# A change to a kernel

A Trainium2 kernel in raw Bass. Each change is traced through the code before it is run; then its result is given, and at the end why.

## The inputs

From the reference program:

~~~python
kernel_name = 'mk_dlrm_tower_d1_rec_r8_53da0d'
~~~

The reference program's inputs, by name, type and shape:

~~~text
dense_ctx: float32 [512, 16]
ids: int32 [512, 32]
tbl_0: float32 [1250, 32]
tbl_1: float32 [1250, 32]
tbl_2: float32 [125000, 32]
tbl_3: float32 [1250, 32]
tbl_4: float32 [12500, 32]
tbl_5: float32 [1250, 32]
tbl_6: float32 [1000, 32]
tbl_7: float32 [12500, 32]
tbl_8: float32 [12500, 32]
tbl_9: float32 [1250, 32]
tbl_10: float32 [1000, 32]
tbl_11: float32 [125000, 32]
tbl_12: float32 [12500, 32]
tbl_13: float32 [1250, 32]
tbl_14: float32 [1250, 32]
tbl_15: float32 [125000, 32]
tbl_16: float32 [125000, 32]
tbl_17: float32 [1000, 32]
tbl_18: float32 [1250, 32]
tbl_19: float32 [1250, 32]
tbl_20: float32 [1000, 32]
tbl_21: float32 [1000, 32]
tbl_22: float32 [1000, 32]
tbl_23: float32 [1000, 32]
tbl_24: float32 [12500, 32]
tbl_25: float32 [1000, 32]
tbl_26: float32 [1250, 32]
tbl_27: float32 [1000, 32]
tbl_28: float32 [1250, 32]
tbl_29: float32 [1250, 32]
tbl_30: float32 [1250, 32]
tbl_31: float32 [1000, 32]
W_top1: float32 [272, 512]
b_top1: float32 [512]
W_top2: float32 [512, 256]
b_top2: float32 [256]
W_top3: float32 [256, 1]
L0_rec_W0: float32 [1024, 128]
L0_rec_W1: float32 [4096, 128]
~~~

## The kernel

This version passes the check below.

~~~python
import concourse.bass as bass
from concourse import mybir
from contextlib import ExitStack
P = 128
F = 32
D = 32
C = 128
HALF = F // 2
QTR = F // 4
ROT = QTR // 2
EXT = QTR + ROT
QPAIRS = QTR * ROT
OWN = 2 * QPAIRS
PAIRS = OWN + QTR * QTR
Q = P // D
BB = P // Q
UB = 8
UNITS = BB // UB
GB = 4
QUARTER_OF_BLOCK = [0, 2, 1, 3]
BANK = 512
EMB_RING = 2
def build(nc, ids, tables, W0, W1, W_top1, b_top1, W_top2, b_top2, W_top3, dense, identity, out, scratch, scratch_q):
    fp32, i32 = mybir.dt.float32, mybir.dt.int32
    ALU, ACT = mybir.AluOpType, mybir.ActivationFunctionType
    B = ids.shape[0]
    TILES = B // P
    NX = dense.shape[1]
    H1, H2 = W_top1.shape[1], W_top2.shape[1]
    M1, M2 = H1 // P, H2 // P
    ctx = ExitStack()
    with ctx:
        def sb(name, shape, dt=fp32):
            return ctx.enter_context(nc.sbuf_tensor(name, shape, dt))
        def sem(name):
            return ctx.enter_context(nc.semaphore(name))
        def view(handle, offset, dims, part=None):
            whole = handle[tuple(slice(None) for _ in handle.shape)] if part is None else \
                handle[(slice(*part),) + tuple(slice(None) for _ in handle.shape[1:])]
            return bass.AP(whole.tensor, whole.offset + offset, [list(whole.ap[0])] + dims)
        idx = sb("idx", [P, TILES, F], i32)
        emb = sb("emb", [P, EMB_RING, F * D])
        ET = sb("ET", [P, 4, EXT, BB])
        z = sb("z", [P, 2, UB, 2 * PAIRS])
        z2 = sb("z2", [P, 2, UB, 2 * F])
        E = sb("E", [P, 2, UB, Q * F])
        T = sb("T", [P, 4 * HALF * P])
        TX, TOWN, TSG = 0, 2 * HALF * P, 3 * HALF * P
        VX = sb("VX", [P, 2, HALF, C])
        VO = sb("VO", [P, HALF, C])
        VS = sb("VS", [P, QTR, C])
        W0g = sb("W0g", [P, QTR, C])
        w1 = sb("w1", [P, F, C])
        w0T = sb("w0T", [P, F * F])
        w0x = sb("w0x", [P, 2, HALF, HALF])
        w0xq = sb("w0xq", [P, 2, 2, QTR, QTR])
        w0sym = sb("w0sym", [P, 4, QTR, EXT])
        w0pair = sb("w0pair", [P, 2, PAIRS])
        corrX = sb("corrX", [P, 2, 2, HALF, C])
        corrO = sb("corrO", [P, 2, HALF, C])
        corrS = sb("corrS", [P, QTR, C])
        ident = sb("ident", [P, P])
        dense_in = sb("dense_in", [P, TILES, NX])
        denseT = sb("denseT", [NX, B])
        wt3 = sb("wt3", [P, M2])
        bt1 = sb("bt1", [P, M1])
        bt2 = sb("bt2", [P, M2])
        x = sb("x", [P, 2, P])
        xd = sb("xd", [NX, P])
        yrow = sb("yrow", [1, B])
        w0 = view(corrX, 0, [[C, F * F // P], [1, C]])
        mlp_room = [0, 2 * M1, 3 * M1, 3 * M1 + M1 * M2, 4 * M1 + M1 * M2, 4 * M1 + M1 * M2 + M2]
        wt1, wt1d, wt2, h1, h2 = (w1[:, lo:hi, :] for lo, hi in zip(mlp_room, mlp_room[1:]))
        wt1 = wt1.rearrange("p (k m) c -> p k (m c)", k=2)
        wt1d = wt1d[0:NX, :, :].rearrange("p m c -> p (m c)")
        wt2 = wt2.rearrange("p (k m) c -> p k (m c)", k=M1)
        cross = T
        cross_q = view(corrX, 2 * HALF * C, [[1, 2 * QTR * C]])
        def bank(name):
            return ctx.enter_context(nc.psum_tensor(name, [P, BANK], fp32))
        pair_ps = [[bank(f"pair{s}_{c}") for c in range(2)] for s in range(2)]
        sg_ps = [bank(f"sg_{c}") for c in range(2)]
        acc_ps = bank("acc")
        hid_ps = bank("hid")
        setup_ps = [pair_ps[0][0], pair_ps[0][1], pair_ps[1][0], pair_ps[1][1], sg_ps[0], sg_ps[1]]
        def x_copy(s, c, col):
            return (view(T, TX + s * HALF * P + col, [[1, GB * Q], [P, HALF]], (0, PAIRS)),
                    view(pair_ps[s][c], (1 - s) * HALF, [[F, GB * Q], [1, HALF]], (0, PAIRS)))
        def own_copy(s, c, col):
            return (view(T, TOWN + col, [[1, GB * Q], [P, HALF]], (s * OWN, (s + 1) * OWN)),
                    view(pair_ps[s][c], s * HALF, [[F, GB * Q], [1, HALF]], (0, OWN)))
        def sg_copy(g, part, c, col):
            return (view(T, TSG + g * QTR * P + col, [[1, GB * Q], [P, QTR]], (64 * part, 64 * part + 64)),
                    view(sg_ps[c], part * QTR, [[HALF, GB * Q], [1, QTR]], (64 * g, 64 * g + 64)))
        ids_loaded = sem("ids_loaded")
        w0_loaded = sem("w0_loaded")
        ident_loaded = sem("ident_loaded")
        w1_loaded = [sem(f"w1_loaded{n}") for n in range(F * C // BANK)]
        dense_loaded = sem("dense_loaded")
        w0g_loaded = sem("w0g_loaded")
        mlp_loaded = sem("mlp_loaded")
        gathered = [sem(f"gathered{i}") for i in range(EMB_RING)]
        setup_mm = sem("setup_mm")
        setup_act = sem("setup_act")
        setup_dve = sem("setup_dve")
        w0x_ready = sem("w0x_ready")
        w0sym_ready = sem("w0sym_ready")
        w0pair_ready = sem("w0pair_ready")
        corr_zero = sem("corr_zero")
        w0pair_zero = sem("w0pair_zero")
        E_zero = sem("E_zero")
        quarters_stored = [sem(f"quarters_stored{s}") for s in range(2)]
        half_stored = [sem(f"half_stored{s}") for s in range(2)]
        corrX_loaded = [sem(f"corrX_loaded{s}") for s in range(2)]
        corrO_loaded = sem("corrO_loaded")
        v_x = sem("v_x")
        v_own = sem("v_own")
        v_squares = sem("v_squares")
        et_ready = sem("et_ready")
        z_ready = sem("z_ready")
        e_ready = sem("e_ready")
        t_formed = sem("t_formed")
        t_act = sem("t_act")
        t_dve = sem("t_dve")
        acc_ready = sem("acc_ready")
        x_ready = sem("x_ready")
        h1_mm = sem("h1_mm")
        h1_ready = sem("h1_ready")
        h2_mm = sem("h2_mm")
        h2_ready = sem("h2_ready")
        y_mm = sem("y_mm")
        y_ready = sem("y_ready")
        y_stored = sem("y_stored")
        WPB = BANK // C
        N_W0T = F * F // BANK
        N_CROSS = N_W0T
        QUARTER_BANKS = QTR // WPB
        CROSS_BANKS = QUARTER_BANKS + 2 * HALF // WPB
        N_X = N_CROSS + 2 * CROSS_BANKS
        N_OWN = N_X + 2 * HALF // WPB
        N_SQ = N_OWN + HALF // WPB
        N_DENSE = N_SQ + QTR // WPB
        N_SETUP = N_DENSE + 1
        def act_banks(n):
            return n if n > 1 else n + 1
        def cross_bank(s, r, w):
            return N_CROSS + s * CROSS_BANKS + r * (HALF // WPB) + w
        def quarter_bank(s, w):
            return cross_bank(s, 2, w)
        MLP_LOADS = 6
        STORES_QUARTER, STORES_HALF = 3, 8
        LOADS_QUARTER, LOADS_HALF = 3, 8
        block = ctx.enter_context(nc.Block())
        @block.sync
        def _(sp):
            sp.dma_start(w0[:, :, :], W0.rearrange("(t p) c -> p t c", p=P)).then_inc(w0_loaded, 16)
            sp.dma_start(ident[:, :], identity).then_inc(ident_loaded, 16)
            sp.dma_start(idx[:, :, :], ids.rearrange("(t p) f -> p t f", p=P)).then_inc(ids_loaded, 16)
            for n in range(F // WPB):
                sp.dma_start(w1[:, n * WPB:(n + 1) * WPB, :],
                             W1.rearrange("(h m) j -> m h j", m=C)[:, n * WPB:(n + 1) * WPB, :]).then_inc(w1_loaded[n], 16)
            for t in range(TILES):
                sp.dma_start(dense_in[:, t, :],
                             dense[t * P:(t + 1) * P, :].rearrange("(q b) n -> b q n", q=Q)).then_inc(dense_loaded, 16)
            for j, quarter in enumerate(QUARTER_OF_BLOCK):
                sp.dma_start(W0g[32 * j:32 * j + F, :, :],
                             W0.rearrange("(f h) c -> f h c", h=F)[:, quarter * QTR:(quarter + 1) * QTR, :])\
                  .then_inc(w0g_loaded, 16)
            def store(dst, src, stored):
                sp.dma_start(dst.rearrange("w o t j -> (o t) w j"), src).then_inc(stored, 16)
            def store_quarters(s):
                sp.wait_ge(setup_act, act_banks(quarter_bank(s, QUARTER_BANKS - 1)))
                for u in range(2):
                    cells, done = scratch_q[2 * s + u], quarters_stored[s]
                    src = cross_q[u * 64:(u + 1) * 64, s * QTR * C:(s + 1) * QTR * C].rearrange("p (w j) -> p w j", j=C)
                    store(cells[0:QTR, 0:QTR, :, :], src, done)
                    store(cells[QTR:EXT, 0:QTR, :, :], src[:, 0:ROT, :], done)
                    store(cells[0:QTR, QTR:EXT, :, :], src[0:ROT * QTR, :, :], done)
            def store_half(s):
                for r in range(2):
                    sp.wait_ge(setup_act, act_banks(cross_bank(s, r, HALF // WPB - 1)))
                    cells, done = scratch[s], half_stored[s]
                    src = cross[:, (s * 2 + r) * HALF * C:(s * 2 + r + 1) * HALF * C].rearrange("p (w j) -> p w j", j=C)
                    o = r * EXT
                    for u in range(2):
                        store(cells[u * EXT:u * EXT + QTR, o:o + QTR, :, :], src[:, u * QTR:(u + 1) * QTR, :], done)
                    own = src[:, r * QTR:(r + 1) * QTR, :]
                    store(cells[o + QTR:o + EXT, o:o + QTR, :, :], own[:, 0:ROT, :], done)
                    store(cells[o:o + QTR, o + QTR:o + EXT, :, :], own[0:ROT * HALF, :, :], done)
            def load_rotations(dst, row, cells, off, so, sw, width, loaded):
                for which, step, rotations in ((0, so, ROT), (1, sw, ROT - 1)):
                    sp.dma_start(dst[row:row + rotations * QTR, which, :, :].rearrange("r t j -> r (t j)"),
                                 bass.AP(cells.tensor, off + step, [[step, rotations], [so + sw, QTR], [1, width]]))\
                      .then_inc(loaded, 16)
            def load_quarter(g):
                so, sw = QTR * C, EXT * QTR * C
                cells = scratch_q[g][:, :, :, :]
                other = (1 - g % 2) * QTR
                load_rotations(corrO[:, :, other:other + QTR, :], g * QPAIRS, cells, 0, so, sw, QTR * C, corrO_loaded)
                row = 32 * QUARTER_OF_BLOCK[g + 1 - 2 * (g % 2)] + g * QTR
                sp.dma_start(corrS[row:row + QTR, :, :].rearrange("r t j -> r (t j)"),
                             bass.AP(cells.tensor, 0, [[so + sw, QTR], [1, QTR * C]])).then_inc(corrO_loaded, 16)
            def load_half(s):
                so, sw = HALF * C, 2 * EXT * HALF * C
                cells = scratch[s][:, :, :, :]
                for u in range(2):
                    load_rotations(corrX[:, s, :, :, :], u * QPAIRS, cells, u * EXT * (so + sw), so, sw, HALF * C,
                                   corrX_loaded[s])
                for which, step_p, step_q in ((0, sw, so), (1, so, sw)):
                    sp.dma_start(corrX[OWN:PAIRS, s, which, :, :].rearrange("r t j -> r (t j)"),
                                 bass.AP(cells.tensor, EXT * step_q, [[step_p, QTR], [step_q, QTR], [1, HALF * C]]))\
                      .then_inc(corrX_loaded[s], 16)
                for v in range(2):
                    row = 32 * QUARTER_OF_BLOCK[2 * (1 - s) + v] + s * HALF
                    sp.dma_start(corrS[row:row + HALF, :, :].rearrange("r t j -> r (t j)"),
                                 bass.AP(cells.tensor, v * QTR * C, [[EXT * (so + sw), 2], [so + sw, QTR], [1, QTR * C]]))\
                      .then_inc(corrX_loaded[s], 16)
            store_half(0)
            store_quarters(0)
            store_half(1)
            store_quarters(1)
            sp.wait_ge(gathered[0], 16 * F)
            sp.wait_ge(corr_zero, 3)
            sp.wait_ge(half_stored[0], 16 * STORES_HALF)
            load_half(0)
            sp.wait_ge(quarters_stored[0], 16 * 2 * STORES_QUARTER)
            load_quarter(0)
            load_quarter(1)
            sp.wait_ge(quarters_stored[1], 16 * 2 * STORES_QUARTER)
            load_quarter(2)
            load_quarter(3)
            sp.wait_ge(half_stored[1], 16 * STORES_HALF)
            load_half(1)
            sp.wait_ge(setup_mm, N_SETUP)
            sp.dma_start(wt1[:, :, :], W_top1[0:2 * C, :].rearrange("(k p) n -> p k n", p=P)).then_inc(mlp_loaded, 16)
            sp.dma_start(wt1d[:, :], W_top1[2 * C:2 * C + NX, :]).then_inc(mlp_loaded, 16)
            sp.dma_start(wt2[:, :, :], W_top2.rearrange("(k p) n -> p k n", p=P)).then_inc(mlp_loaded, 16)
            sp.dma_start(wt3[:, :], W_top3).then_inc(mlp_loaded, 16)
            sp.dma_start(bt1[:, :], b_top1).then_inc(mlp_loaded, 16)
            sp.dma_start(bt2[:, :], b_top2).then_inc(mlp_loaded, 16)
            sp.wait_ge(y_ready, TILES)
            sp.dma_start(out.rearrange("b o -> o b"), yrow[0:1, :]).then_inc(y_stored, 16)
            sp.wait_ge(y_stored, 16)
        @block.gpsimd
        def _(pool):
            pool.wait_ge(ids_loaded, 16)
            for t in range(TILES):
                if t >= EMB_RING:
                    pool.wait_ge(et_ready, t - EMB_RING + 1)
                for f in range(F):
                    pool.indirect_dma_start(
                        out=emb[:, t % EMB_RING, f * D:(f + 1) * D], out_offset=None, in_=tables[f][:, :],
                        in_offset=bass.IndirectOffsetOnAxis(ap=idx[:, t, f:f + 1], axis=0),
                    ).then_inc(gathered[t % EMB_RING], 16)
        @block.scalar
        def _(act):
            def setup_copy(n, dst, rows=P):
                act.wait_ge(setup_mm, n + 1)
                nc.scalar.copy(dst, setup_ps[n % 6][0:rows, :]).then_inc(setup_act, 1)
            def spread(u, ring):
                for q in range(Q):
                    lo, hi = q * D, (q + 1) * D
                    nc.scalar.copy(view(E, ring * UB * Q * F + q * F, [[Q * F, UB], [QTR, 4], [1, QTR]], (lo, hi)),
                                   view(ET, u * UB, [[1, UB], [EXT * BB, 4], [BB, QTR]], (lo, hi)))
                nc.scalar.copy(view(z2, ring * UB * 2 * F + F, [[2 * F, UB], [QTR, 4], [1, QTR]]),
                               view(ET, u * UB, [[1, UB], [EXT * BB, 4], [BB, QTR]])).then_inc(e_ready, 1)
            def empty(u, c, group):
                col = (u * UB + c * GB) * Q
                act.wait_ge(t_formed, group)
                for part in range(2):
                    nc.scalar.copy(*sg_copy(0, part, c, col))
                nc.scalar.copy(*own_copy(0, c, col))
                nc.scalar.copy(*x_copy(0, c, col)).then_inc(t_act, 1)
            def mlp_input(t):
                act.wait_ge(acc_ready, t + 1)
                nc.scalar.copy(xd[:, :], denseT[:, bass.ts(t, P)])
                nc.scalar.copy(x[:, :, :], acc_ps[:, 0:2 * P].rearrange("p (k b) -> p k b", k=2)).then_inc(x_ready, 1)
            def mlp_hidden1(t):
                act.wait_ge(h1_mm, t + 1)
                for m in range(M1):
                    last = nc.scalar.activation(h1[:, m, :], hid_ps[:, m * P:(m + 1) * P], ACT.Relu, bias=bt1[:, m:m + 1])
                last.then_inc(h1_ready, 1)
            def mlp_hidden2(t):
                act.wait_ge(h2_mm, t + 1)
                for m in range(M2):
                    last = nc.scalar.activation(h2[:, m, :], hid_ps[:, m * P:(m + 1) * P], ACT.Relu, bias=bt2[:, m:m + 1])
                last.then_inc(h2_ready, 1)
            def mlp_output(t):
                act.wait_ge(y_mm, t + 1)
                nc.scalar.copy(yrow[0:1, bass.ts(t, P)].rearrange("o (q b) -> o b q", q=Q),
                               hid_ps[0:1, 0:P].rearrange("o (b q) -> o b q", q=Q)).then_inc(y_ready, 1)
            def tile(t, first):
                act.wait_ge(et_ready, t + 1)
                for u in range(UNITS):
                    if not (first and u < 2):
                        act.wait_ge(t_formed, 2 * (t * UNITS + u) - 2)
                    spread(u, u % 2)
                    if first and u == 1:
                        for s in range(2):
                            act.wait_ge(half_stored[s], 16 * STORES_HALF)
                    if not first:
                        if u == 1:
                            mlp_input(t - 1)
                        if u == 3:
                            mlp_hidden1(t - 1)
                    if u >= 1:
                        for c in range(2):
                            empty(u - 1, c, 2 * (t * UNITS + u - 1) + c + 1)
                for c in range(2):
                    empty(UNITS - 1, c, 2 * (t * UNITS + UNITS - 1) + c + 1)
                if not first:
                    mlp_hidden2(t - 1)
                    mlp_output(t - 1)
            setup_copy(0, w0T[:, 0:BANK])
            for s in range(2):
                for r in range(2):
                    for w in range(HALF // WPB):
                        setup_copy(cross_bank(s, r, w), view(cross, (s * 2 + r) * HALF * C + w * BANK, [[1, BANK]]))
                for w in range(QUARTER_BANKS):
                    setup_copy(quarter_bank(s, w), cross_q[:, s * QTR * C + w * BANK:s * QTR * C + (w + 1) * BANK])
            for n in range(N_X, N_OWN):
                setup_copy(n, view(VX, (n - N_X) * BANK, [[1, BANK]]))
            for n in range(N_OWN, N_SQ):
                setup_copy(n, view(VO, (n - N_OWN) * BANK, [[1, BANK]]))
            for n in range(N_SQ, N_DENSE):
                setup_copy(n, view(VS, (n - N_SQ) * BANK, [[1, BANK]]))
            setup_copy(N_DENSE, denseT[:, :], NX)
            act.wait_ge(E_zero, 1)
            tile(0, True)
            act.wait_ge(mlp_loaded, 16 * MLP_LOADS)
            with act.Fori(1, TILES) as t:
                tile(t, False)
            mlp_input(TILES - 1)
            mlp_hidden1(TILES - 1)
            mlp_hidden2(TILES - 1)
            mlp_output(TILES - 1)
        @block.vector
        def _(dve):
            def correct_x(s):
                dve.wait_ge(corrX_loaded[s], 16 * LOADS_HALF)
                for which in range(2):
                    v = VX[0:PAIRS, s, :, :]
                    nc.vector.tensor_tensor(v, v, corrX[0:PAIRS, s, which, :, :], ALU.add).then_inc(v_x, 1)
                    dve.wait_ge(v_x, 2 * s + which + 1)
            def correct_own():
                dve.wait_ge(corrO_loaded, 16 * 4 * LOADS_QUARTER)
                for which in range(2):
                    nc.vector.tensor_tensor(VO[:, :, :], VO[:, :, :], corrO[:, which, :, :], ALU.add).then_inc(v_own, 1)
                    dve.wait_ge(v_own, which + 1)
            def transpose_tile(t, slot, gathers):
                dve.wait_ge(gathered[slot], gathers)
                for g in range(4):
                    nc.vector.transpose(view(ET, g * EXT * BB, [[1, QTR * BB]]), emb[:, slot, g * QTR * D:(g + 1) * QTR * D])
                    last = nc.vector.transpose(view(ET, (g * EXT + QTR) * BB, [[1, ROT * BB]]),
                                               emb[:, slot, g * QTR * D:(g * QTR + ROT) * D])
                last.then_inc(et_ready, 1)
                dve.wait_ge(et_ready, t + 1)
            def products(u, ring):
                o, zo = u * UB, ring * UB * 2 * PAIRS
                for g in range(4):
                    nc.vector.tensor_tensor(
                        view(z, zo + g // 2 * PAIRS + g % 2 * QPAIRS, [[2 * PAIRS, UB], [QTR, ROT], [1, QTR]]),
                        view(ET, g * EXT * BB + o, [[1, UB], [0, ROT], [BB, QTR]]),
                        view(ET, g * EXT * BB + BB + o, [[1, UB], [BB, ROT], [BB, QTR]]), ALU.mult)
                for s in range(2):
                    nc.vector.tensor_tensor(
                        view(z, zo + s * PAIRS + OWN, [[2 * PAIRS, UB], [QTR, QTR], [1, QTR]]),
                        view(ET, 2 * s * EXT * BB + o, [[1, UB], [BB, QTR], [0, QTR]]),
                        view(ET, (2 * s + 1) * EXT * BB + o, [[1, UB], [0, QTR], [BB, QTR]]), ALU.mult)
                e = view(ET, o, [[1, UB], [EXT * BB, 4], [BB, QTR]])
                nc.vector.tensor_tensor(view(z2, ring * UB * 2 * F, [[2 * F, UB], [QTR, 4], [1, QTR]]),
                                        e, e, ALU.mult).then_inc(z_ready, 1)
            def empty(u, c, group):
                col = (u * UB + c * GB) * Q
                dve.wait_ge(t_formed, group)
                for part in range(2):
                    nc.vector.tensor_copy(*sg_copy(1, part, c, col))
                nc.vector.tensor_copy(*own_copy(1, c, col))
                nc.vector.tensor_copy(*x_copy(1, c, col)).then_inc(t_dve, 1)
            def tile(t, slot, gathers, first):
                if not first:
                    dve.wait_ge(e_ready, t * UNITS)
                transpose_tile(t, slot, gathers)
                for u in range(UNITS):
                    if not (first and u < 2):
                        dve.wait_ge(t_formed, 2 * (t * UNITS + u) - 2)
                    products(u, u % 2)
                    if first and u == 1:
                        for s in range(2):
                            dve.wait_ge(half_stored[s], 16 * STORES_HALF)
                    if u >= 1:
                        for c in range(2):
                            empty(u - 1, c, 2 * (t * UNITS + u - 1) + c + 1)
                if first:
                    dve.wait_ge(setup_act, act_banks(N_SETUP - 1))
                    correct_x(0)
                for c in range(2):
                    empty(UNITS - 1, c, 2 * (t * UNITS + UNITS - 1) + c + 1)
                if first:
                    correct_own()
                    correct_x(1)
                    nc.vector.tensor_tensor(VS[:, :, :], VS[:, :, :], corrS[:, :, :], ALU.add).then_inc(v_squares, 1)
            nc.vector.memset(w0pair[:, :, :], 0.0).then_inc(w0pair_zero, 1)
            nc.vector.memset(E[:, :, :, :], 0.0).then_inc(E_zero, 1)
            dve.wait_ge(setup_mm, 2)
            nc.vector.tensor_copy(w0T[:, BANK:2 * BANK], setup_ps[1][:, :]).then_inc(setup_dve, 1)
            dve.wait_ge(setup_act, 1)
            dve.wait_ge(setup_dve, 1)
            for s in range(2):
                nc.vector.tensor_tensor(w0x[:, s, :, :],
                                        view(w0T, s * HALF * F + (1 - s) * HALF, [[F, HALF], [1, HALF]]),
                                        view(w0T, (1 - s) * HALF * F + s * HALF, [[1, HALF], [F, HALF]]), ALU.add)
            for u in range(2):
                last = nc.vector.tensor_tensor(
                    view(w0xq, u * QTR * QTR, [[2 * QTR * QTR, 2], [QTR, QTR], [1, QTR]]),
                    view(w0T, u * QTR * F + (1 - u) * QTR, [[HALF * (F + 1), 2], [F, QTR], [1, QTR]]),
                    view(w0T, (1 - u) * QTR * F + u * QTR, [[HALF * (F + 1), 2], [1, QTR], [F, QTR]]), ALU.add)
            last.then_inc(w0x_ready, 1)
            for q0, q1 in ((0, QTR), (QTR, EXT)):
                last = nc.vector.tensor_tensor(
                    view(w0sym, q0, [[QTR * EXT, 4], [EXT, QTR], [1, q1 - q0]]),
                    view(w0T, 0, [[QTR * (F + 1), 4], [F, QTR], [1, q1 - q0]]),
                    view(w0T, 0, [[QTR * (F + 1), 4], [1, QTR], [F, q1 - q0]]), ALU.add)
            last.then_inc(w0sym_ready, 1)
            dve.wait_ge(w0sym_ready, 1)
            dve.wait_ge(w0x_ready, 1)
            dve.wait_ge(w0pair_zero, 1)
            for s in range(2):
                nc.vector.tensor_copy(view(w0pair, s * PAIRS, [[QPAIRS, 2], [QTR, ROT - 1], [1, QTR]]),
                                      view(w0sym, 2 * s * QTR * EXT + 1, [[QTR * EXT, 2], [1, ROT - 1], [EXT + 1, QTR]]))
            nc.vector.tensor_copy(view(w0pair, QTR * (ROT - 1), [[PAIRS, 2], [QPAIRS, 2], [1, ROT]]),
                                  view(w0sym, ROT, [[2 * QTR * EXT, 2], [QTR * EXT, 2], [EXT + 1, ROT]]))
            nc.vector.tensor_copy(w0pair[:, :, OWN:PAIRS], view(w0xq, 0, [[2 * QTR * QTR, 2], [1, QTR * QTR]]))\
              .then_inc(w0pair_ready, 1)
            nc.vector.memset(corrX[0:OWN, :, 1, :, :], 0.0).then_inc(corr_zero, 1)
            nc.vector.memset(corrO[:, :, :, :], 0.0).then_inc(corr_zero, 1)
            nc.vector.memset(corrS[:, :, :], 0.0).then_inc(corr_zero, 1)
            tile(0, 0, 16 * F, True)
            tile(1, 1, 16 * F, False)
            with dve.Fori(1, TILES // EMB_RING) as i:
                for slot in range(EMB_RING):
                    tile(i * EMB_RING + slot, slot, (i + 1) * (16 * F), False)
        @block.tensor
        def _(pe):
            def setup_bank(n):
                if n - 6 == 1:
                    pe.wait_ge(setup_dve, 1)
                elif n >= 6:
                    pe.wait_ge(setup_act, act_banks(n - 6))
                return setup_ps[n % 6]
            def w1_fields(h):
                return w1[:, h:h + WPB, :].rearrange("m w j -> m (w j)")
            def form(u, t, first):
                ring = u % 2
                pe.wait_ge(z_ready, t * UNITS + u + 1)
                pe.wait_ge(e_ready, t * UNITS + u + 1)
                for c in range(2):
                    if not (first and u == 0):
                        pe.wait_ge(t_act, 2 * (t * UNITS + u) + c - 1)
                        pe.wait_ge(t_dve, 2 * (t * UNITS + u) + c - 1)
                    for b in range(GB):
                        bb = c * GB + b
                        for s in range(2):
                            nc.tensor.matmul(pair_ps[s][c][0:PAIRS, b * Q * F:(b + 1) * Q * F],
                                             z[:, ring, bb, s * PAIRS:(s + 1) * PAIRS], E[:, ring, bb, :],
                                             start=True, stop=True)
                    for b in range(GB):
                        bb = c * GB + b
                        for g in range(2):
                            for half in range(2):
                                row = 32 * (2 * g + half)
                                last = nc.tensor.matmul(
                                    sg_ps[c][row:row + F, b * Q * HALF:(b + 1) * Q * HALF], z2[:, ring, bb, g * F:(g + 1) * F],
                                    view(E, (ring * UB + bb) * Q * F + half * HALF, [[F, Q], [1, HALF]]),
                                    start=True, stop=True)
                    last.then_inc(t_formed, 1)
            def contract(t, wait_v, between):
                def t_part(offset):
                    return view(T, offset, [[1, P]])
                out1, out2 = acc_ps[:, 0:P], acc_ps[:, P:2 * P]
                pe.wait_ge(t_act, 2 * UNITS * (t + 1))
                pe.wait_ge(t_dve, 2 * UNITS * (t + 1))
                if wait_v:
                    pe.wait_ge(w0g_loaded, 16 * 4)
                for h in range(QTR):
                    nc.tensor.matmul(out1, W0g[:, h, :], t_part(TSG + (QTR + h) * P), start=(h == 0), stop=(h == QTR - 1))
                def contract_x(s):
                    if wait_v:
                        pe.wait_ge(v_x, 2 * (s + 1))
                    for h in range(HALF):
                        nc.tensor.matmul(out2, VX[:, s, h, :], t_part(TX + (s * HALF + h) * P),
                                         start=(s == 0 and h == 0), stop=False)
                contract_x(0)
                if between:
                    between()
                if wait_v:
                    pe.wait_ge(v_own, 2)
                for h in range(HALF):
                    nc.tensor.matmul(out2, VO[:, h, :], t_part(TOWN + h * P), start=False, stop=False)
                contract_x(1)
                if wait_v:
                    pe.wait_ge(v_squares, 1)
                for h in range(QTR):
                    last = nc.tensor.matmul(out2, VS[:, h, :], t_part(TSG + h * P), start=False, stop=(h == QTR - 1))
                last.then_inc(acc_ready, 1)
            def mlp1(t):
                pe.wait_ge(x_ready, t + 1)
                for m in range(M1):
                    o = hid_ps[:, m * P:(m + 1) * P]
                    for k in range(2):
                        nc.tensor.matmul(o, wt1[:, k, m * P:(m + 1) * P], x[:, k, :], start=(k == 0), stop=False)
                    last = nc.tensor.matmul(o, wt1d[:, m * P:(m + 1) * P], xd[:, :], start=False, stop=True)
                last.then_inc(h1_mm, 1)
            def mlp2(t):
                pe.wait_ge(h1_ready, t + 1)
                for m in range(M2):
                    for k in range(M1):
                        last = nc.tensor.matmul(hid_ps[:, m * P:(m + 1) * P], wt2[:, k, m * P:(m + 1) * P],
                                                h1[:, k, :], start=(k == 0), stop=(k == M1 - 1))
                last.then_inc(h2_mm, 1)
            def mlp3(t):
                pe.wait_ge(h2_ready, t + 1)
                for k in range(M2):
                    last = nc.tensor.matmul(hid_ps[0:1, 0:P], wt3[:, k:k + 1], h2[:, k, :], start=(k == 0), stop=(k == M2 - 1))
                last.then_inc(y_mm, 1)
            pe.wait_ge(ident_loaded, 16)
            pe.wait_ge(w0_loaded, 16)
            for n in range(N_W0T):
                for i in range(BANK // P):
                    last = nc.tensor.transpose(setup_ps[n][:, i * P:(i + 1) * P], w0[:, n * (BANK // P) + i, :], ident[:, :])
                last.then_inc(setup_mm, 1)
            pe.wait_ge(w0x_ready, 1)
            for s in range(2):
                for r in range(2):
                    for w in range(HALF // WPB):
                        if r == 0:
                            pe.wait_ge(w1_loaded[s * (HALF // WPB) + w], 16)
                        nc.tensor.matmul(setup_bank(cross_bank(s, r, w))[:, :],
                                         w0x[:, s, r * QTR:(r + 1) * QTR, :].rearrange("m o t -> m (o t)"),
                                         w1_fields(s * HALF + w * WPB), start=True, stop=True).then_inc(setup_mm, 1)
                for w in range(QUARTER_BANKS):
                    ps = setup_bank(quarter_bank(s, w))
                    for u in range(2):
                        last = nc.tensor.matmul(ps[64 * u:64 * u + 64, :], w0xq[:, s, u, :, :].rearrange("m o t -> m (o t)"),
                                                w1_fields((2 * s + u) * QTR + w * WPB), start=True, stop=True)
                    last.then_inc(setup_mm, 1)
            pe.wait_ge(w0pair_ready, 1)
            for s in range(2):
                for w in range(HALF // WPB):
                    nc.tensor.matmul(setup_bank(N_X + s * (HALF // WPB) + w)[:, :], w0pair[:, s, :],
                                     w1_fields((1 - s) * HALF + w * WPB), start=True, stop=True).then_inc(setup_mm, 1)
            for w in range(HALF // WPB):
                ps = setup_bank(N_OWN + w)
                for s in range(2):
                    last = nc.tensor.matmul(ps[s * OWN:(s + 1) * OWN, :], w0pair[:, s, 0:OWN],
                                            w1_fields(s * HALF + w * WPB), start=True, stop=True)
                last.then_inc(setup_mm, 1)
            for w in range(QTR // WPB):
                ps = setup_bank(N_SQ + w)
                for j, quarter in enumerate(QUARTER_OF_BLOCK):
                    last = nc.tensor.matmul(ps[32 * j:32 * j + F, :], w0T[:, 0:F * F:F + 1],
                                            w1_fields(quarter * QTR + w * WPB), start=True, stop=True)
                last.then_inc(setup_mm, 1)
            pe.wait_ge(dense_loaded, 16 * TILES)
            ps = setup_bank(N_DENSE)
            for t in range(TILES):
                last = nc.tensor.transpose(ps[0:NX, t * P:(t + 1) * P], dense_in[:, t, :], ident[:, :])
            last.then_inc(setup_mm, 1)
            pe.wait_ge(setup_act, act_banks(N_SETUP - 1))
            for u in range(UNITS):
                form(u, 0, True)
            contract(0, True, None)
            pe.wait_ge(mlp_loaded, 16 * MLP_LOADS)
            with pe.Fori(1, TILES) as t:
                form(0, t, False)
                form(1, t, False)
                mlp1(t - 1)
                form(2, t, False)
                form(3, t, False)
                mlp2(t - 1)
                contract(t, False, lambda: mlp3(t - 1))
            mlp1(TILES - 1)
            mlp2(TILES - 1)
            mlp3(TILES - 1)
def kernel(**inputs):
    import numpy as np
    import concourse.bacc as bacc
    from concourse.bass_utils import run_bass_kernel_spmd
    nc = bacc.Bacc("TRN2", target_bir_lowering=False, num_devices=1)
    arrays = {}
    def given(name, array):
        array = np.ascontiguousarray(array)
        arrays[name] = array
        return nc.dram_tensor(name, array.shape, mybir.dt.from_np(array.dtype), kind="ExternalInput").ap()
    ids = given("ids_in", inputs["ids"])
    tables = [given(f"tbl_{f}_in", inputs[f"tbl_{f}"]) for f in range(F)]
    by_partition = {name: np.asarray(inputs[name]).reshape(-1, P).T for name in ("b_top1", "b_top2", "W_top3")}
    args = [given(name + "_in", by_partition.get(name, inputs[name])) for name in
            ("L0_rec_W0", "L0_rec_W1", "W_top1", "b_top1", "W_top2", "b_top2", "W_top3", "dense_ctx")]
    identity = given("identity_in", np.eye(P, dtype=np.float32))
    out = nc.dram_tensor("out_y", (ids.shape[0], 1), mybir.dt.float32, kind="ExternalOutput").ap()
    scratch = [nc.dram_tensor(f"cross_scratch{s}", (2 * EXT, 2 * EXT, HALF, C), mybir.dt.float32, kind="Internal").ap()
               for s in range(2)]
    scratch_q = [nc.dram_tensor(f"cross_scratch_quarter{g}", (EXT, EXT, QTR, C), mybir.dt.float32, kind="Internal").ap()
                 for g in range(4)]
    build(nc, ids, tables, *args, identity, out, scratch, scratch_q)
    result = run_bass_kernel_spmd(nc, [arrays], core_ids=[0])
    return result.results[0]["out_y"]
~~~

## The check

Each version is built for the chip and then run in the instruction-level simulator with its race detector on. The run must end, and the outputs must be finite and agree with the reference within bounds. A version can fail by a data race, a semaphore race, a deadlock, NaN or inf, wrong values, a read of memory that it has not written, or a refusal by the build. The simulator fills memory that was never written with NaN and refuses most reads of bytes that still belong to an earlier tile.

## Change 1, to the kernel above

~~~diff
--- before.py
+++ after.py
@@ -99,7 +99,7 @@
         dense_loaded = sem("dense_loaded")
         w0g_loaded = sem("w0g_loaded")
         mlp_loaded = sem("mlp_loaded")
-        gathered = [sem(f"gathered{i}") for i in range(EMB_RING)]
+        gathered = [[sem(f"gathered{i}_{g}") for g in range(4)] for i in range(EMB_RING)]
         setup_mm = sem("setup_mm")
         setup_act = sem("setup_act")
         setup_dve = sem("setup_dve")
@@ -117,7 +117,7 @@
         v_own = sem("v_own")
         v_squares = sem("v_squares")
         et_ready = sem("et_ready")
-        z_ready = sem("z_ready")
+        z_ready = [sem(f"z_ready{s}") for s in range(2)]
         e_ready = sem("e_ready")
         t_formed = sem("t_formed")
         t_act = sem("t_act")
@@ -153,9 +153,9 @@
         block = ctx.enter_context(nc.Block())
         @block.sync
         def _(sp):
+            sp.dma_start(idx[:, :, :], ids.rearrange("(t p) f -> p t f", p=P)).then_inc(ids_loaded, 16)
             sp.dma_start(w0[:, :, :], W0.rearrange("(t p) c -> p t c", p=P)).then_inc(w0_loaded, 16)
             sp.dma_start(ident[:, :], identity).then_inc(ident_loaded, 16)
-            sp.dma_start(idx[:, :, :], ids.rearrange("(t p) f -> p t f", p=P)).then_inc(ids_loaded, 16)
             for n in range(F // WPB):
                 sp.dma_start(w1[:, n * WPB:(n + 1) * WPB, :],
                              W1.rearrange("(h m) j -> m h j", m=C)[:, n * WPB:(n + 1) * WPB, :]).then_inc(w1_loaded[n], 16)
@@ -219,7 +219,8 @@
             store_quarters(0)
             store_half(1)
             store_quarters(1)
-            sp.wait_ge(gathered[0], 16 * F)
+            for g in range(4):
+                sp.wait_ge(gathered[0][g], 16 * QTR)
             sp.wait_ge(corr_zero, 3)
             sp.wait_ge(half_stored[0], 16 * STORES_HALF)
             load_half(0)
@@ -246,12 +247,12 @@
             pool.wait_ge(ids_loaded, 16)
             for t in range(TILES):
                 if t >= EMB_RING:
-                    pool.wait_ge(et_ready, t - EMB_RING + 1)
+                    pool.wait_ge(et_ready, 2 * (t - EMB_RING + 1))
                 for f in range(F):
                     pool.indirect_dma_start(
                         out=emb[:, t % EMB_RING, f * D:(f + 1) * D], out_offset=None, in_=tables[f][:, :],
                         in_offset=bass.IndirectOffsetOnAxis(ap=idx[:, t, f:f + 1], axis=0),
-                    ).then_inc(gathered[t % EMB_RING], 16)
+                    ).then_inc(gathered[t % EMB_RING][f // QTR], 16)
         @block.scalar
         def _(act):
             def setup_copy(n, dst, rows=P):
@@ -267,8 +268,9 @@
             def empty(u, c, group):
                 col = (u * UB + c * GB) * Q
                 act.wait_ge(t_formed, group)
-                for part in range(2):
-                    nc.scalar.copy(*sg_copy(0, part, c, col))
+                for g in range(2):
+                    for part in range(2):
+                        nc.scalar.copy(*sg_copy(g, part, c, col))
                 nc.scalar.copy(*own_copy(0, c, col))
                 nc.scalar.copy(*x_copy(0, c, col)).then_inc(t_act, 1)
             def mlp_input(t):
@@ -290,7 +292,7 @@
                 nc.scalar.copy(yrow[0:1, bass.ts(t, P)].rearrange("o (q b) -> o b q", q=Q),
                                hid_ps[0:1, 0:P].rearrange("o (b q) -> o b q", q=Q)).then_inc(y_ready, 1)
             def tile(t, first):
-                act.wait_ge(et_ready, t + 1)
+                act.wait_ge(et_ready, 2 * (t + 1))
                 for u in range(UNITS):
                     if not (first and u < 2):
                         act.wait_ge(t_formed, 2 * (t * UNITS + u) - 2)
@@ -336,69 +338,72 @@
             mlp_output(TILES - 1)
         @block.vector
         def _(dve):
-            def correct_x(s):
+            def correct_x(s, which):
                 dve.wait_ge(corrX_loaded[s], 16 * LOADS_HALF)
-                for which in range(2):
-                    v = VX[0:PAIRS, s, :, :]
-                    nc.vector.tensor_tensor(v, v, corrX[0:PAIRS, s, which, :, :], ALU.add).then_inc(v_x, 1)
-                    dve.wait_ge(v_x, 2 * s + which + 1)
-            def correct_own():
+                v = VX[:, s, :, :]
+                nc.vector.tensor_tensor(v, v, corrX[:, s, which, :, :], ALU.add).then_inc(v_x, 1)
+                dve.wait_ge(v_x, 2 * s + which + 1)
+            def correct_own(which):
                 dve.wait_ge(corrO_loaded, 16 * 4 * LOADS_QUARTER)
-                for which in range(2):
-                    nc.vector.tensor_tensor(VO[:, :, :], VO[:, :, :], corrO[:, which, :, :], ALU.add).then_inc(v_own, 1)
-                    dve.wait_ge(v_own, which + 1)
-            def transpose_tile(t, slot, gathers):
-                dve.wait_ge(gathered[slot], gathers)
-                for g in range(4):
+                nc.vector.tensor_tensor(VO[:, :, :], VO[:, :, :], corrO[:, which, :, :], ALU.add).then_inc(v_own, 1)
+                dve.wait_ge(v_own, which + 1)
+            def transpose_half(t, s, slot, gathers):
+                for g in range(2 * s, 2 * s + 2):
+                    dve.wait_ge(gathered[slot][g], gathers)
                     nc.vector.transpose(view(ET, g * EXT * BB, [[1, QTR * BB]]), emb[:, slot, g * QTR * D:(g + 1) * QTR * D])
                     last = nc.vector.transpose(view(ET, (g * EXT + QTR) * BB, [[1, ROT * BB]]),
                                                emb[:, slot, g * QTR * D:(g * QTR + ROT) * D])
                 last.then_inc(et_ready, 1)
-                dve.wait_ge(et_ready, t + 1)
-            def products(u, ring):
-                o, zo = u * UB, ring * UB * 2 * PAIRS
-                for g in range(4):
-                    nc.vector.tensor_tensor(
-                        view(z, zo + g // 2 * PAIRS + g % 2 * QPAIRS, [[2 * PAIRS, UB], [QTR, ROT], [1, QTR]]),
-                        view(ET, g * EXT * BB + o, [[1, UB], [0, ROT], [BB, QTR]]),
-                        view(ET, g * EXT * BB + BB + o, [[1, UB], [BB, ROT], [BB, QTR]]), ALU.mult)
-                for s in range(2):
-                    nc.vector.tensor_tensor(
-                        view(z, zo + s * PAIRS + OWN, [[2 * PAIRS, UB], [QTR, QTR], [1, QTR]]),
-                        view(ET, 2 * s * EXT * BB + o, [[1, UB], [BB, QTR], [0, QTR]]),
-                        view(ET, (2 * s + 1) * EXT * BB + o, [[1, UB], [0, QTR], [BB, QTR]]), ALU.mult)
-                e = view(ET, o, [[1, UB], [EXT * BB, 4], [BB, QTR]])
-                nc.vector.tensor_tensor(view(z2, ring * UB * 2 * F, [[2 * F, UB], [QTR, 4], [1, QTR]]),
-                                        e, e, ALU.mult).then_inc(z_ready, 1)
+                dve.wait_ge(et_ready, 2 * t + s + 1)
+            def products(u, ring, s):
+                o, zo = u * UB, ring * UB * 2 * PAIRS + s * PAIRS
+                for v in range(2):
+                    eo = (2 * s + v) * EXT * BB + o
+                    nc.vector.tensor_tensor(view(z, zo + v * QPAIRS, [[2 * PAIRS, UB], [QTR, ROT], [1, QTR]]),
+                                            view(ET, eo, [[1, UB], [0, ROT], [BB, QTR]]),
+                                            view(ET, eo + BB, [[1, UB], [BB, ROT], [BB, QTR]]), ALU.mult)
+                eo = 2 * s * EXT * BB + o
+                nc.vector.tensor_tensor(view(z, zo + OWN, [[2 * PAIRS, UB], [QTR, QTR], [1, QTR]]),
+                                        view(ET, eo, [[1, UB], [BB, QTR], [0, QTR]]),
+                                        view(ET, eo + EXT * BB, [[1, UB], [0, QTR], [BB, QTR]]), ALU.mult)
+                e = view(ET, eo, [[1, UB], [EXT * BB, 2], [BB, QTR]])
+                nc.vector.tensor_tensor(view(z2, ring * UB * 2 * F + s * HALF, [[2 * F, UB], [QTR, 2], [1, QTR]]),
+                                        e, e, ALU.mult).then_inc(z_ready[s], 1)
             def empty(u, c, group):
                 col = (u * UB + c * GB) * Q
                 dve.wait_ge(t_formed, group)
-                for part in range(2):
-                    nc.vector.tensor_copy(*sg_copy(1, part, c, col))
                 nc.vector.tensor_copy(*own_copy(1, c, col))
                 nc.vector.tensor_copy(*x_copy(1, c, col)).then_inc(t_dve, 1)
             def tile(t, slot, gathers, first):
                 if not first:
                     dve.wait_ge(e_ready, t * UNITS)
-                transpose_tile(t, slot, gathers)
+                for s in range(2):
+                    transpose_half(t, s, slot, gathers)
+                    for u in range(2):
+                        if not first and s == 0:
+                            dve.wait_ge(t_formed, 2 * (t * UNITS + u) - 2)
+                        products(u, u, s)
+                if first:
+                    for s in range(2):
+                        dve.wait_ge(half_stored[s], 16 * STORES_HALF)
                 for u in range(UNITS):
-                    if not (first and u < 2):
+                    if u >= 2:
                         dve.wait_ge(t_formed, 2 * (t * UNITS + u) - 2)
-                    products(u, u % 2)
-                    if first and u == 1:
                         for s in range(2):
-                            dve.wait_ge(half_stored[s], 16 * STORES_HALF)
+                            products(u, u % 2, s)
                     if u >= 1:
                         for c in range(2):
                             empty(u - 1, c, 2 * (t * UNITS + u - 1) + c + 1)
-                if first:
-                    dve.wait_ge(setup_act, act_banks(N_SETUP - 1))
-                    correct_x(0)
+                            if first and u == UNITS - 1:
+                                dve.wait_ge(setup_act, act_banks(N_SETUP - 1))
+                                correct_x(0, c)
                 for c in range(2):
                     empty(UNITS - 1, c, 2 * (t * UNITS + UNITS - 1) + c + 1)
                 if first:
-                    correct_own()
-                    correct_x(1)
+                    correct_own(0)
+                    correct_own(1)
+                    correct_x(1, 0)
+                    correct_x(1, 1)
                     nc.vector.tensor_tensor(VS[:, :, :], VS[:, :, :], corrS[:, :, :], ALU.add).then_inc(v_squares, 1)
             nc.vector.memset(w0pair[:, :, :], 0.0).then_inc(w0pair_zero, 1)
             nc.vector.memset(E[:, :, :, :], 0.0).then_inc(E_zero, 1)
@@ -435,11 +440,11 @@
             nc.vector.memset(corrX[0:OWN, :, 1, :, :], 0.0).then_inc(corr_zero, 1)
             nc.vector.memset(corrO[:, :, :, :], 0.0).then_inc(corr_zero, 1)
             nc.vector.memset(corrS[:, :, :], 0.0).then_inc(corr_zero, 1)
-            tile(0, 0, 16 * F, True)
-            tile(1, 1, 16 * F, False)
+            tile(0, 0, 16 * QTR, True)
+            tile(1, 1, 16 * QTR, False)
             with dve.Fori(1, TILES // EMB_RING) as i:
                 for slot in range(EMB_RING):
-                    tile(i * EMB_RING + slot, slot, (i + 1) * (16 * F), False)
+                    tile(i * EMB_RING + slot, slot, (i + 1) * (16 * QTR), False)
         @block.tensor
         def _(pe):
             def setup_bank(n):
@@ -452,7 +457,8 @@
                 return w1[:, h:h + WPB, :].rearrange("m w j -> m (w j)")
             def form(u, t, first):
                 ring = u % 2
-                pe.wait_ge(z_ready, t * UNITS + u + 1)
+                for s in range(2):
+                    pe.wait_ge(z_ready[s], t * UNITS + u + 1)
                 pe.wait_ge(e_ready, t * UNITS + u + 1)
                 for c in range(2):
                     if not (first and u == 0):
~~~

### Trace

1. The diff, in order.
- `gathered` becomes [slot][g], 2 by 4 semaphores. `z_ready` becomes two semaphores, one per half s.
- SP: the `idx` load is issued first. SP waits for four `gathered[0][g]` at 16*QTR.
- Pool: waits `et_ready` at 2*(t-1) and increments `gathered[slot][f // QTR]`.
- ACT: `empty` copies sg for g=0 and g=1 into T at TSG. `tile` waits `et_ready` at 2*(t+1).
- DVE: `correct_x`/`correct_own` take `which`, and VX/corrX are used on all partitions. The transpose is split in halves, and `products` is split by s. `empty` loses its sg copies. In `tile`, units 0 and 1 are formed per half, the `half_stored` waits move, and `correct_x(0, c)` moves between the empties of unit 2.
- The gather counts passed in become 16*QTR. PE: `form` waits on both `z_ready`.

2. Constants: QTR=8, ROT=4, EXT=12, QPAIRS=32, OWN=64, PAIRS=64+64=128, BB=32, UNITS=4. `setup_copy(N_DENSE, denseT[:, :], NX)` fills [NX, B] from one 512-column bank, so B=512 and TILES=4. Since PAIRS equals P, `VX[:, s, :, :]` names the same bytes as `VX[0:PAIRS, ...]`. For corrX at which=0, rows 0:64 come from two rotation loads of 32 rows, and rows 64:128 from the OWN:PAIRS load. At which=1, rows 0:64 are zeroed by the memset and partly loaded. Nothing unwritten is read.

3. Gather semaphores. f//8 runs over 0..3 with 8 gathers of 16 each, so 128 per tile per g. `tile(0, 0, 16 * QTR, True)` waits 128 on slot 0. `tile(1, 1, 128)` waits 128 on slot 1. In the Fori, i=1 waits (1+1)*128=256. These are full totals, so no partial DMA count can meet them, provided the next round cannot start early. Pool for t=2 waits `et_ready` ≥ 2, and the second increment of tile 0 comes after DVE has waited on all four g. Tile 2 increments therefore begin only from 128 exactly. SP's wait of 128 on slot 0 is met by tile 0's increments alone, with no mixing. For t=3 the wait is 4, after tile 1's second half.

4. Could Pool overwrite emb while the second half is being transposed? Tile 0 gives `et_ready` 1 after g=0,1 and 2 after g=2,3. Pool waits 2, so all reads of slot 0 are complete. This closes.

5. `et_ready` values on DVE: `dve.wait_ge(et_ready, 2 * t + s + 1)` gives t=0: 1, 2; t=1: 3, 4; t=3: 7, 8. DVE is the sole incrementer. ACT waits 2, 4, 6, 8, so `spread` never reads ET before both halves have landed. The products of half s read only ET groups 2s and 2s+1, which is what the s-th wait covers. The same-engine read after write the Trainium skill warns about (VectorE: the DRAIN does not protect it) is covered by these waits.

6. ET overwritten while still read? Transposes of tile t follow `dve.wait_ge(e_ready, t * UNITS)`, so ACT's spreads of tile t-1 are done. DVE's own product reads for unit 3 of tile t-1 fed `z_ready`, then `form`, then `t_formed`, which the last `empty` waited for. Half-1 transposes write groups 2,3 while half-0 products read groups 0,1: disjoint.

7. Addresses in `products`. For s=1, v=0 the z offset is 128+0 and for v=1 it is 128+32. The old code for g=2,3 gave g//2*128 + g%2*32, the same. ET offset (2s+v)*EXT*BB equals g*EXT*BB. The largest row read is 1+3+7=11, inside EXT=12, written by the ROT transpose. The cross product goes to zo+64, from groups 2s and 2s+1, as before. z2 takes s*16 plus [8,2],[1,8], columns 0..15 and 16..31, with ET groups 2s, 2s+1. ACT writes columns 32..63. Disjoint and complete.

8. Ring reuse of z and z2. At t=1, u=0 the wait is `t_formed` ≥ 6, so units 0..2 are formed and ring 0 (last used by unit 2) is free. At u=1 the wait is 8, so unit 3 is done. The s=1 products issue later on the same queue, after those waits. For u=2 the wait is 10, unit 4 formed; u=3 waits 12. At t=0, u=2 waits 2 and u=3 waits 4.

9. Does PE form too soon? `z_ready[0]` reaches 2 before `z_ready[1]` reaches 1 in tile 0. `form(0)` waits for both at 1, and `form(1)` for both at 2. Each s has exactly one increment per unit, in unit order, so tile t unit u gives t*4+u+1 on each. Each increment sits on the z2 multiply issued after that half's z writes on DVE's strict FIFO queue.

10. Sg copies all on ACT. `sg_copy(1, part, c, col)` reads PSUM partitions 64..127 of sg_ps[c] and writes T partitions 64*part.. at TSG+8*P. It is fp32, starts are at quadrant multiples, and ScalarE may read PSUM. All four quadrants of sg_ps were written by `form` rows 0, 32, 64, 96. `act.wait_ge(t_formed, group)` precedes. PE's next write of sg_ps[c] waits `t_act`, incremented on the x_copy after all sg copies. DVE no longer touches these banks, and pair_ps[0] remains ACT's, pair_ps[1] DVE's, so no bank collision appears. `contract` waits `t_act` ≥ 2*4*(t+1), covering the moved bytes. Their overwrite in the next tile comes after `t_formed` of a form queued behind `contract`.

11. T aliases `cross`, still being stored by SP. ACT waits both `half_stored` before `empty(0)`, which covers the newly added g=1 destination. DVE's waits now stand after the first two units' products and before the loop whose u=1 trip empties unit 0. Both precede the first T write.

12. Deadlock through the moved corrections? In tile 0 at u=3: products(3), empty(2,0) brings `t_dve` to 5, then DVE waits `setup_act` and `corrX_loaded[0]` ≥ 128. The latter needs SP past `store_quarters(1)`, `gathered[0][g]`, `corr_zero` ≥ 3 and `half_stored[0]`. These need ACT setup copies, PE setup matmuls, Pool's tile 0 gathers, and DVE memsets issued before tile 0. None needs DVE's tile 0. LOADS_HALF is 4+2+2=8, matching 128. Then empty(2,1) waits `t_formed` 6, and form(2) needs `z_ready`/`e_ready` 3 and `t_act`/`t_dve` 3 and 4, none of which needs DVE past this point. No cycle.

13. Correction counts. `v_x` goes 1, 2 for s=0 and 3, 4 for s=1, each followed by its own wait before the next add to the same VX. The s=1 pair reuses `which` 0, 1 in order. `v_own` goes 1, 2. PE waits 2, 2, 4 and `v_squares` 1: all reached. VX is final from ACT before the first add, since `act_banks(N_SETUP - 1)` is all ACT setup copies, and that wait still stands before `correct_x(0, 0)`, which precedes own, x(1) and VS.

14. SP order: moving `idx` first alters no dependency, since w0 and ident have separate semaphores. Seven more semaphores bring the named total to 57, below the 256 on the core, of which some are reserved. No SBUF or PSUM grows. Register expressions `2 * t + s + 1` and `2 * (t + 1)` use the add and multiply forms already used for `t_formed`.

15. Weighing: no fault found. The riskiest new access is the half-0 product reading ET before the tile is fully transposed, with PE consuming z from two separately signalled halves. It is closed by `dve.wait_ge(et_ready, 2 * t + s + 1)` and `pe.wait_ge(z_ready[s], t * UNITS + u + 1)`. The version is expected to pass.

Verdict before the run: it passes the check (chance of passing: 92 in 100).

### Result

The version passed the check.

## Why change 1 passed

A near version failed with a data race:

~~~text
RaceCondition: Single-core race (core 0)
READ(z) without proper synchronization with prior op WRITE(z) which is DVE instruction #33, but this READ is only synchronized with DVE instructions through #32.
Prior Instruction I-912 : DVE TensorTensor wait:S[et_ready]>=2 out=[dt.float32@z_set+128:[[4096, 128], [256, 8], [1, 32]]] in=[dt.float32@ET_set+768:[[1536, 128], [1, 8], [0, 4], [32, 8]], dt.float32@ET_set+800:[[1536, 128], [1, 8], [32, 4], [32, 8]]] op=AluOpType.mult 
[cut]
~~~

From that version to this one:

~~~diff
--- before.py
+++ after.py
@@ -118,5 +118,5 @@
         v_squares = sem("v_squares")
         et_ready = sem("et_ready")
-        z_ready = sem("z_ready")
+        z_ready = [sem(f"z_ready{s}") for s in range(2)]
         e_ready = sem("e_ready")
         t_formed = sem("t_formed")
@@ -369,5 +369,5 @@
                 e = view(ET, eo, [[1, UB], [EXT * BB, 2], [BB, QTR]])
                 nc.vector.tensor_tensor(view(z2, ring * UB * 2 * F + s * HALF, [[2 * F, UB], [QTR, 2], [1, QTR]]),
-                                        e, e, ALU.mult).then_inc(z_ready, 1)
+                                        e, e, ALU.mult).then_inc(z_ready[s], 1)
             def empty(u, c, group):
                 col = (u * UB + c * GB) * Q
@@ -458,5 +458,6 @@
             def form(u, t, first):
                 ring = u % 2
-                pe.wait_ge(z_ready, 2 * (t * UNITS + u + 1))
+                for s in range(2):
+                    pe.wait_ge(z_ready[s], t * UNITS + u + 1)
                 pe.wait_ge(e_ready, t * UNITS + u + 1)
                 for c in range(2):
~~~

The weakest place is the start of each tile. There `for u in range(2)` sits inside `for s in range(2)`, so DVE finishes half 0 of units 0 and 1 before half 1 of unit 0.

With one counter and `pe.wait_ge(z_ready, 2 * (t * UNITS + u + 1))`, tile 0 has its value 2 after (s=0, u=0) and (s=0, u=1). `form(0)` may then read z[:, 0, bb, 128:256], which half 1 has not yet written.

The near version's message shows this. I-912 writes z+128, that is `s * PAIRS` with s=1 in ring 0, and waits `et_ready` >= 2, as the first half-1 product does. The read is ordered only through DVE #32, and the write is #33. Coverage up to #32 likely comes through `e_ready`, since ACT waits `et_ready` >= 2 before its spreads.

In this version `.then_inc(z_ready[s], 1)` gives each half its own count, which rises once per unit in unit order. `pe.wait_ge(z_ready[s], t * UNITS + u + 1)` for both s therefore requires both halves of that unit. The deciding rule comes from the code: a wait on a summed count need not prove both halves of a unit when the order of the increments differs from the one that the reader's value assumes. The message confirms it.

On a chip. No chip run of this version is shown, and a pass in the simulator leaves that open.

The trace in hindsight. The forecast was right. Step 9 decided it: it saw that `z_ready[0]` reaches 2 before `z_ready[1]` reaches 1, and that `form(0)` waits for both. It did not say what a single summed counter would have allowed; the near version's run supplies that. Recounted: 57 semaphores, `gathered` full at 128 and 256, `t_dve` at 5 before `correct_x(0, 0)`, and `t_formed` waits of 6, 8, 10 and 12 in tile 1 all hold. The pass settles, for the simulator only, the doubts over the sg copies moved to ACT, the earlier `correct_x(0, c)` and the split transposes. No step rested on left-out lines.

To carry over. When a producer's work is split into parts and its loop order is changed, list the order of the increments and check that the consumer's count cannot be met by one part's later units; a counter per part, each in unit order, meets this.
